# A change to a kernel

A Trainium2 kernel in Tile. Each change is traced through the code before it is run; then its result is given, and at the end why.

## The inputs

From the reference program:

~~~python
kernel_name = 'mk_flamingo_gated_d4_seqx_r4_d1a5c8'
~~~

The reference program's inputs, by name, type and shape:

~~~text
x: float32 [2, 1024, 256]
ctx_1024: float32 [2, 64, 256]
fside_BxS2_0: float32 [2, 64]
mask_BxSxS2_ik1: int32 [2, 1024, 64]
g_xattn: float32 [4]
g_ffn: float32 [4]
L0_xattn_Wq: float32 [256, 256]
L0_xattn_Wk: float32 [256, 256]
L0_xattn_Wv: float32 [256, 256]
L0_xattn_Wo: float32 [256, 256]
L0_ffn_Wg: float32 [8, 256]
L0_ffn_W1: float32 [8, 256, 1024]
L0_ffn_b1: float32 [8, 1024]
L0_ffn_W2: float32 [8, 1024, 256]
L0_ffn_b2: float32 [8, 256]
L1_xattn_Wq: float32 [256, 256]
L1_xattn_Wk: float32 [256, 256]
L1_xattn_Wv: float32 [256, 256]
L1_xattn_Wo: float32 [256, 256]
L1_ffn_ln1_w: float32 [256]
L1_ffn_ln2_w: float32 [256]
L1_ffn_Wq: float32 [256, 256]
L1_ffn_bq: float32 [256]
L1_ffn_Wk: float32 [256, 64]
L1_ffn_bk: float32 [64]
L1_ffn_Wv: float32 [256, 64]
L1_ffn_bv: float32 [64]
L1_ffn_qn_w: float32 [16]
L1_ffn_kn_w: float32 [16]
L1_ffn_Wg: float32 [16, 16]
L1_ffn_bg: float32 [16]
L1_ffn_Wo: float32 [256, 256]
L1_ffn_bo: float32 [256]
L1_ffn_Wr: float32 [256, 8]
L1_ffn_br: float32 [8]
L1_ffn_W1: float32 [8, 256, 1024]
L1_ffn_b1: float32 [8, 1024]
L1_ffn_W2: float32 [8, 512, 256]
L1_ffn_b2: float32 [8, 256]
L2_xattn_Wq: float32 [256, 256]
L2_xattn_bq: float32 [256]
L2_xattn_Wk: float32 [256, 256]
L2_xattn_bk: float32 [256]
L2_xattn_Wv: float32 [256, 256]
L2_xattn_bv: float32 [256]
L2_ffn_weight_q: int8 [256, 256]
L2_ffn_weight_scale: float32 [256]
L2_ffn_bias: float32 [256]
L3_xattn_ln_media_w: float32 [256]
L3_xattn_ln_media_b: float32 [256]
L3_xattn_ln_lat_w: float32 [256]
L3_xattn_ln_lat_b: float32 [256]
L3_xattn_Wq: float32 [256, 512]
L3_xattn_Wk: float32 [256, 512]
L3_xattn_Wv: float32 [256, 512]
L3_xattn_Wout: float32 [512, 256]
L3_ffn_gate_w: float32 [16, 256]
L3_ffn_w1: float32 [16, 128, 256]
L3_ffn_w2: float32 [16, 256, 128]
L3_ffn_sfc1: float32 [512, 256]
L3_ffn_sfc2: float32 [512, 256]
L3_ffn_sfc3: float32 [256, 512]
~~~

## The kernel

This version passes the check below. Parts that the changes do not touch are left out, as marked.

~~~python
# ... lines 1 to 4 stand in the diff
from concourse import mybir
from concourse.bass import ts
# ... lines 7 to 12 stand in the diff
ALU = mybir.AluOpType
AX = mybir.AxisListType
P = 128
B, S, D = 2, 1024, 256
T = B * S
NT = T // P
SB = S // P
DC = D // P
L = 64
NG = T // 512
E0, H0 = 8, 1024
C0 = int(round(2 * T * 1.05 / E0))
CP0 = 540
E1, H1 = 8, 512
NQ, NKV, HD = 16, 4, 16
E3, H3, S3 = 16, 128, 512
H3X, D3X = 8, 64
MAGIC = 12582912.0
class Net:
    def __init__(self, ctx, tc, a, out):
# ... lines 33 to 39 stand in the diff
        c = self.const
        self.x = [c.tile([P, D], F32, tag=f"x{i}", name=f"x{i}") for i in range(NT)]
        for i in range(NT):
            nc.sync.dma_start(out=self.x[i], in_=a["x"][ts(i, P), :])
        self.ctxT = c.tile([P, DC, B, 2, L], F32, tag="ctxT", name="ctxT")
        nc.sync.dma_start(
            out=self.ctxT.rearrange("p c b j l -> p c (b j l)"),
            in_=a["ctxT"].rearrange("(c p) n -> p c n", p=P),
        )
        self.ident = c.tile([P, P], F32, tag="ident", name="ident")
        make_identity(nc, self.ident)
        self.ones = c.tile([P, P], F32, tag="ones", name="ones")
        nc.gpsimd.memset(self.ones, 1.0)
        self.bm = c.tile([P, 8], F32, tag="bm", name="bm")
        nc.sync.dma_start(out=self.bm, in_=a["head_mask"])
        self.hm = c.tile([P, 2], F32, tag="hm", name="hm")
        nc.gpsimd.memset(self.hm, 0.0)
        nc.gpsimd.memset(self.hm[0:64, 0:1], 1.0)
        nc.gpsimd.memset(self.hm[64:128, 1:2], 1.0)
        g = c.tile([P, 8], F32, tag="g", name="g")
        nc.sync.dma_start(out=g[:, 0:4], in_=a["g_xattn"].partition_broadcast(P))
# ... lines 61 to 70 stand in the diff
            self.nc.vector.tensor_copy(out, in_)
        else:
            self.nc.scalar.copy(out, in_)
    def load_w(self, pool, name, cols, tag=None, eng=None):
        src = self.a[name]
        k = src.shape[0] // P
        w = pool.tile([P, k, cols], F32, tag=tag or name, name=name)
        (eng or self.nc.sync).dma_start(out=w, in_=src.rearrange("(k p) c -> p k c", p=P))
        return w
# ... lines 80 to 83 left out
    def rsqrt(self, out, in_, eps, scale=1.0):
# ... lines 85 to 87 left out
        nc.vector.reciprocal(out, out)
    def layernorm(self, src, dst, n):
# ... lines 90 to 97 left out
        for i in range(n):
            nc.vector.tensor_scalar(
                dst[i], src[i], mv[:, i, 0:1], rstd[:, i : i + 1], ALU.subtract, ALU.mult
            )
    def transposed(self, src, dst, n, evac=None):
        nc = self.nc
        for g in range(0, n, 4):
            m = min(4, n - g)
            for c in range(DC):
                t = self.ps("tr")
                for j in range(m):
                    nc.tensor.transpose(t[:, ts(j, P)], src[g + j][:, ts(c, P)], self.ident)
                o = dst[:, c, g * P : (g + m) * P]
                if evac is None:
                    self.evac(o, t[:, : m * P])
                else:
                    evac(o, t[:, : m * P], c)
    def project_T(self, w, xT, dst, scale=None, bias=None):
        nc = self.nc
        kc = w.shape[1]
        for m in range(w.shape[2] // P):
            for t0 in range(0, dst.shape[2], 512):
# ... lines 120 to 127 left out
                if bias is not None:
                    nc.vector.tensor_scalar(
                        o, p[:, :n], bias[:, m : m + 1], 1.0 if scale is None else scale,
# ... lines 131 to 134 left out
                else:
                    self.evac(o, p[:, :n])
    @staticmethod
    def overlapped(items, *stages):
        items = list(items)
        n = len(stages)
        for k in range(len(items) + n - 1):
            for j in range(n):
                if 0 <= k - j < len(items):
                    items[k - j] = stages[j](*items[k - j])
# ... lines 145 to 148 left out
    def first_max(self, pool, v, rev, oh):
# ... lines 150 to 152 left out
        nc.vector.tensor_reduce(mx, v, AX.X, ALU.max)
        pri = pool.tile([P, n, e], F32, tag="fm_pri", name="fm_pri")
        nc.vector.tensor_tensor(pri, v, mx[:, :, None].to_broadcast([P, n, e]), ALU.is_equal)
        nc.vector.tensor_tensor(pri, pri, rev[:, None, :].to_broadcast([P, n, e]), ALU.mult)
        pm = pool.tile([P, n], F32, tag="fm_pm", name="fm_pm")
        nc.vector.tensor_reduce(pm, pri, AX.X, ALU.max)
        nc.vector.tensor_tensor(oh, pri, pm[:, :, None].to_broadcast([P, n, e]), ALU.is_equal)
# ... lines 160 to 166 left out
    def ctx_kv(self, pool, wk, wv, bk=None, bv=None):
# ... lines 168 to 170 left out
        for c in range(DC):
# ... lines 172 to 178 left out
            kT = pool.tile([P, B, L], F32, tag="kT", name="kT", bufs=2)
            src = p[:, : B * L].rearrange("p (b l) -> p b l", b=B)
            if bk is None:
                nc.vector.tensor_copy(kT, src)
            else:
                nc.vector.tensor_scalar(kT, src, bk[:, c : c + 1], None, ALU.add)
            for b in range(B):
                nc.vector.tensor_tensor(
                    kbd[:, c, b], kT[:, b, None, :].to_broadcast([P, 8, L]),
                    self.bm[:, :, None].to_broadcast([P, 8, L]), ALU.mult,
                )
        for b in range(B):
# ... lines 191 to 201 left out
            nc.vector.tensor_tensor(
                vblk[:, b, :, :, 0:16], v.rearrange("p (q j c) -> p q j c", q=8, j=2),
                self.hm[:, None, :, None].to_broadcast([P, 8, 2, 16]), ALU.mult,
            )
            nc.vector.tensor_copy(
                vblk[:, b, :, :, 16], self.hm[:, None, :].to_broadcast([P, 8, 2])
            )
        return kbd, vblk
    def attn_tail(self, pool, i, po, wo, gate, some=None):
        nc = self.nc
        po = po[:, :272].rearrange("p (h c) -> p h c", c=17)
        r = pool.tile([P, 16], F32, tag="rden", name="rden", bufs=3)
        if some is None:
            nc.vector.reciprocal(r, po[:, :, 16])
        else:
            nc.vector.tensor_scalar(r, po[:, :, 16], some, None, ALU.mult)
            nc.vector.reciprocal(r, r)
            nc.vector.tensor_scalar(r, r, some, None, ALU.mult)
        o = pool.tile([P, D], F32, tag="o", name="o", bufs=3)
        nc.vector.tensor_tensor(
            o.rearrange("p (h c) -> p h c", c=16), po[:, :, 0:16],
            r[:, :, None].to_broadcast([P, 16, 16]), ALU.mult,
# ... lines 224 to 227 left out
        t = self.ps("ot")
        for c in range(DC):
            nc.tensor.transpose(t[:, ts(c, P)], o[:, ts(c, P)], self.ident)
        oT = pool.tile([P, D], F32, tag="oT", name="oT", bufs=3)
        nc.scalar.copy(oT, t[:, :D])
        y = self.ps("wo")
        for c in range(DC):
            nc.tensor.matmul(y[:, :D], oT[:, ts(c, P)], wo[:, c, :], start=c == 0, stop=c == DC - 1)
        self.add_gated(i, y[:, :D], gate)
    def ln_T(self, pool, keep=None):
# ... lines 238 to 240 left out
        xnT = pool.tile([P, DC, T], F32, tag="xnT", name="xnT")
# ... lines 242 to 244 left out
    def l0_xattn(self):
        nc, tc = self.nc, self.tc
        with ExitStack() as es:
            pool = es.enter_context(tc.tile_pool(name="l0x", bufs=1))
            wq, wk, wv, wo = (
                self.load_w(pool, f"L0_xattn_W{k}T", D, tag=f"w{k}") for k in "qkvo"
# ... lines 251 to 254 left out
            qT = pool.tile([P, DC, T], F32, tag="qT", name="qT")
            self.project_T(wq, xnT, qT, scale=D**-0.5)
            for b in range(B):
                es_, vz = [], []
                for p in range(8):
                    s = self.psA("s")
                    for h in range(2):
                        nc.tensor.matmul(
                            s[:, ts(h, 512)],
                            kbd[:, p // 4, b, 2 * (p % 4) : 2 * (p % 4) + 2, :].rearrange("p h l -> p (h l)"),
                            qT[:, p // 4, b * S + h * 512 : b * S + (h + 1) * 512],
                            start=True, stop=True,
                        )
                    nm = pool.tile([P, 1], F32, tag="nm", name="nm", bufs=4)
                    nc.vector.tensor_reduce(nm, s, AX.X, ALU.max, negate=True)
                    e = pool.tile([P, S], F32, tag="e", name="e", bufs=10)
                    z = pool.tile([P, 1], F32, tag="z", name="z", bufs=4)
                    nc.scalar.activation(e, s, AF.Exp, bias=nm, accum_out=z)
                    nc.vector.reciprocal(z, z)
# ... lines 274 to 277 left out
                    es_.append(e)
                    vz.append(v)
                for t in range(SB):
                    po = self.ps("po")
                    for p in range(8):
                        nc.tensor.matmul(
                            po[:, ts(p, 34)], es_[p][:, ts(t, P)], vz[p], start=True, stop=True
                        )
                    self.attn_tail(pool, b * SB + t, po, wo, 0)
    def ctx_attn(self, pool, qT, kbd, vblk, wo, gate, bias_row=None, masks=None, some=None):
        nc = self.nc
        def scores(i):
            b = i // SB
            s = self.psA("s")
            for c in range(DC):
                nc.tensor.matmul(
                    s[:, ts(c, 512)], qT[:, c, ts(i, P)],
                    kbd[:, c, b].rearrange("p h l -> p (h l)"),
                    start=True, stop=bias_row is None,
                )
                if bias_row is not None:
                    nc.tensor.matmul(
                        s[:, ts(c, 512)], self.ones[0:1, :], bias_row[0:1, b, :],
                        start=False, stop=True,
                    )
            s3 = s.rearrange("p (h l) -> p h l", l=L)
            e = pool.tile([P, 16, L], F32, tag="e", name="e", bufs=3)
            src = s3
            if masks is not None:
                nc.vector.tensor_tensor(
                    e, s3, masks[:, i, None, :].to_broadcast([P, 16, L]), ALU.add
                )
                src = e
            mx = pool.tile([P, 16], F32, tag="mx", name="mx", bufs=3)
            nc.vector.tensor_reduce(mx, src, AX.X, ALU.max)
            nc.vector.tensor_tensor(
                e, src, mx[:, :, None].to_broadcast([P, 16, L]), ALU.subtract
            )
            ef = e.rearrange("p h l -> p (h l)")
            nc.scalar.activation(ef, ef, AF.Exp)
            return i, ef
        def values(i, ef):
            b = i // SB
            eT = pool.tile([P, 8, P], F32, tag="eT", name="eT", bufs=2)
            for g in range(2):
                t = self.ps("et")
                for j in range(4):
                    nc.tensor.transpose(t[:, ts(j, P)], ef[:, ts(4 * g + j, P)], self.ident)
                o = eT[:, 4 * g : 4 * g + 4, :].rearrange("p j q -> p (j q)")
                (nc.scalar.copy if g else nc.vector.tensor_copy)(o, t)
            po = self.ps("po")
            for p in range(8):
                nc.tensor.matmul(
                    po[:, ts(p, 34)], eT[:, p, :], vblk[:, b, p].rearrange("p j c -> p (j c)"),
                    start=True, stop=True,
                )
            self.attn_tail(pool, i, po, wo, gate, None if some is None else some[:, i : i + 1])
        self.overlapped([(i,) for i in range(NT)], scores, values)
    def l1_xattn(self):
        with self.tc.tile_pool(name="l1x", bufs=1) as pool:
            wq, wk, wv, wo = (
                self.load_w(pool, f"L1_xattn_W{k}T", D, tag=f"w{k}") for k in "qkvo"
            )
            bias = pool.tile([1, B, 8 * L], F32, tag="bias", name="bias")
            self.nc.sync.dma_start(out=bias, in_=self.a["bias_rows"][None, :, :])
            kbd, vblk = self.ctx_kv(pool, wk, wv)
            xnT = self.ln_T(pool)
            qT = pool.tile([P, DC, T], F32, tag="qT", name="qT")
            self.project_T(wq, xnT, qT, scale=0.25)
            self.ctx_attn(pool, qT, kbd, vblk, wo, 1, bias_row=bias)
    def l2_xattn(self):
        nc = self.nc
        with self.tc.tile_pool(name="l2x", bufs=1) as pool:
            wq, wk, wv = (self.load_w(pool, f"L2_xattn_W{k}T", D, tag=f"w{k}") for k in "qkv")
# ... lines 352 to 359 left out
            nc.vector.tensor_scalar(mask, mi, 1.0, -1.0e30, ALU.is_equal, ALU.mult)
            some = pool.tile([P, NT], F32, tag="some", name="some")
            nc.vector.tensor_reduce(some, mask, AX.X, ALU.max)
# ... lines 363 to 365 left out
            qT = pool.tile([P, DC, T], F32, tag="qT", name="qT")
            self.project_T(wq, xnT, qT, scale=D**-0.5, bias=bq)
            self.ctx_attn(pool, qT, kbd, vblk, None, 2, masks=mask, some=some)
    def l0_ffn(self):
        nc, tc, a = self.nc, self.tc, self.a
        NB = 2 * NT
        rows = E0 * CP0
        disp = self.dram.tile([rows + 2 * T, D], F32, tag="disp", name="disp")
        ybuf = self.dram.tile([rows, D], F32, tag="ybuf", name="ybuf")
        with ExitStack() as es:
            pool = es.enter_context(tc.tile_pool(name="l0f", bufs=1))
            wp = es.enter_context(tc.tile_pool(name="l0w", bufs=2))
            zero = pool.tile([P, rows * D // P // 4], F32, tag="zero", name="zero")
            nc.gpsimd.memset(zero, 0.0)
            flat = disp[0:rows, :].rearrange("r d -> (r d)").rearrange("(p f) -> p f", p=P)
# ... lines 381 to 388 left out
            back = pool.tile([P, NB], I32, tag="back", name="back")
            with tc.tile_pool(name="l0r", bufs=1) as rp:
                xn = [rp.tile([P, D], F32, tag=f"xn{i}", name=f"xn{i}") for i in range(NT)]
                xnT = self.ln_T(rp, xn)
                self.l0_route(rp, xnT, wg, keep, slot, back)
                for j in range(NB):
                    nc.gpsimd.indirect_dma_start(
                        out=disp[:, :],
                        out_offset=bass.IndirectOffsetOnAxis(ap=slot[:, j : j + 1], axis=0),
# ... lines 398 to 400 left out
            HC = H0 // P
# ... lines 402 to 404 left out
            for e in range(E0):
# ... lines 406 to 416 left out
                last = CP0 - full * P
                nc.sync.dma_start(
                    out=xe[:last, full, :], in_=disp[e * CP0 + full * P : (e + 1) * CP0, :]
                )
                xeT = wp.tile([P, DC, CP0], F32, tag="xeT", name="xeT")
                for c in range(DC):
                    t = self.psA("xt")
                    for n, (r, m) in enumerate(tiles):
                        nc.tensor.transpose(
                            t[:, r : r + m], xe[:m, n, ts(c, P)], self.ident[:m, :m]
                        )
                    self.evac(xeT[:, c, :], t[:, :CP0])
                hT = wp.tile([P, HC, CP0], F32, tag="hT", name="hT")
                for hc in range(HC):
                    p = self.psA("h")
# ... lines 432 to 439 left out
                    nc.scalar.activation(
                        hT[:, hc, :].rearrange("p (u n) -> p u n", u=2), p2[:, :, :half],
                        AF.Gelu, bias=b1[:, e, hc : hc + 1],
                    )
                y = wp.tile([P, len(tiles), D], F32, tag="y", name="y")
                for n, (r, m) in enumerate(tiles):
                    p = self.ps("yp")
                    for hc in range(HC):
                        nc.tensor.matmul(
                            p[:m, :D], hT[:, hc, r : r + m], w2[:, hc, :],
# ... lines 450 to 456 left out
                nc.sync.dma_start(
                    out=ybuf[e * CP0 + full * P : (e + 1) * CP0, :], in_=y[:last, full, :]
                )
            for j in range(NB):
                yt = pool.tile([P, D], F32, tag="yt", name="yt", bufs=6)
                nc.gpsimd.indirect_dma_start(
                    out=yt, out_offset=None, in_=ybuf[:, :],
                    in_offset=bass.IndirectOffsetOnAxis(ap=back[:, j : j + 1], axis=0),
# ... lines 465 to 469 left out
    def l0_route(self, pool, xnT, wg, keep, slot, back):
        nc = self.nc
        NB = 2 * NT
# ... lines 473 to 480 left out
        nc.vector.tensor_reduce(mx, lg, AX.X, ALU.max)
        gt = pool.tile(G, F32, tag="gt", name="gt")
        nc.vector.tensor_tensor(gt, lg, mx[:, :, None].to_broadcast(G), ALU.subtract)
        nc.scalar.activation(gt, gt, AF.Exp)
        sm = pool.tile([P, NT], F32, tag="sm", name="sm")
        nc.vector.tensor_reduce(sm, gt, AX.X, ALU.add)
        nc.vector.reciprocal(sm, sm)
        nc.vector.tensor_tensor(gt, gt, sm[:, :, None].to_broadcast(G), ALU.mult)
# ... lines 489 to 502 left out
        acc = pool.tile([P, NB, E0], F32, tag="acc0", name="acc0")
        af = acc.rearrange("p j e -> p (j e)")
        nc.vector.memset(acc[:, 0, :], 0.0)
        nc.vector.tensor_copy(af[:, E0:], total[:, : (NB - 1) * E0])
        sh = 1
        while sh < NB:
            nxt = pool.tile([P, NB, E0], F32, tag=f"acc{sh}", name=f"acc{sh}")
            nc.vector.tensor_copy(nxt[:, :sh, :], acc[:, :sh, :])
            nc.vector.tensor_tensor(nxt[:, sh:, :], acc[:, sh:, :], acc[:, : NB - sh, :], ALU.add)
            acc = nxt
            sh *= 2
        cnt = pool.tile([P, NB, E0], F32, tag="cnt", name="cnt")
        cf = cnt.rearrange("p j e -> p (j e)")
        nc.vector.tensor_tensor(cf, within, acc.rearrange("p j e -> p (j e)"), ALU.add)
        nc.vector.tensor_tensor(cf, cf, ohf, ALU.mult)
        pos = pool.tile([P, NB], F32, tag="pos", name="pos")
        nc.vector.tensor_reduce(pos, cnt, AX.X, ALU.add)
        nc.vector.tensor_tensor(cnt, oh, rev[:, None, :].to_broadcast([P, NB, E0]), ALU.mult)
        base = pool.tile([P, NB], F32, tag="base", name="base")
        nc.vector.tensor_reduce(base, cnt, AX.X, ALU.add)
# ... lines 523 to 527 left out
        nc.gpsimd.iota(spare_i, pattern=[[P, NB]], base=E0 * CP0, channel_multiplier=1)
# ... lines 529 to 531 left out
        nc.vector.tensor_tensor(f, f, spare, ALU.subtract)
# ... lines 533 to 537 left out
        nc.vector.tensor_copy(back, pos)
        nc.vector.tensor_tensor(keep, keep, fits, ALU.mult)
        nc.vector.tensor_scalar(keep, keep, self.tg[:, 4:5], None, ALU.mult)
    def rms_T(self, pool, src, w, dst, rows=None):
        nc = self.nc
        ss = self.stat.tile([P, NT], F32, tag="ss", name="ss")
        for i in range(NT):
            sq = pool.tile([P, D], F32, tag="sq", name="sq", bufs=2)
            nc.scalar.activation(sq, src[i], AF.Square, accum_out=ss[:, i : i + 1])
# ... lines 547 to 549 left out
        for i in range(NT):
            h = pool.tile([P, D], F32, tag="hn", name="hn", bufs=6)
            nc.vector.tensor_scalar(h, src[i], r[:, i : i + 1], None, ALU.mult)
            if rows is not None:
                nc.sync.dma_start(out=rows[ts(i, P), :], in_=h)
            hn.append(h)
        self.transposed(
            hn, dst, NT,
            evac=lambda o, p, c: nc.vector.tensor_scalar(o, p, w[:, c : c + 1], None, ALU.mult),
        )
    def l1_ffn(self):
        nc, tc, a = self.nc, self.tc, self.a
        with ExitStack() as es:
            pool = es.enter_context(tc.tile_pool(name="l1f", bufs=1))
# ... lines 564 to 567 left out
            nc.sync.dma_start(out=ln2, in_=a["L1_ffn_ln2_w"])
            self.layernorm(self.x, u, NT)
            self.l1_attention(u, ln1)
            self.l1_experts(u, ln2)
    def l1_attention(self, u, ln1):
        nc, tc, a = self.nc, self.tc, self.a
        NH = NQ + NKV
        with ExitStack() as es:
            pool = es.enter_context(tc.tile_pool(name="l1a", bufs=1))
# ... lines 577 to 582 stand in the diff
            nc.sync.dma_start(out=wgbd, in_=a["L1_ffn_WgBD"])
            bg = pool.tile([P, 1], F32, tag="bg", name="bg")
# ... lines 585 to 664 stand in the diff
                    o = oT[:, c, ts(g, 512)]
                    nc.tensor.matmul(p, wgbd, o, start=True, stop=True)
                    sg = pool.tile([P, 512], F32, tag="sg", name="sg", bufs=2)
                    nc.scalar.activation(sg, p, AF.Sigmoid, bias=bg)
                    nc.vector.tensor_tensor(o, o, sg, ALU.mult)
            for i in range(NT):
                p = self.ps("wo")
                for c in range(DC):
                    nc.tensor.matmul(
                        p[:, :D], oT[:, c, ts(i, P)], wo[:, c, :], start=c == 0, stop=c == DC - 1
                    )
# ... lines 676 to 682 stand in the diff
        for k in range(DC):
            nc.tensor.matmul(
                p[:, :384], hT[:, k, ts(i, P)], wqkv[:, k, :], start=k == 0, stop=k == DC - 1
            )
# ... lines 687 to 693 stand in the diff
        t = pool.tile([P, NH, HD], F32, tag="t", name="t", bufs=2)
        x1, x2 = qk[:, :, :HF], qk[:, :, HF:]
        nc.vector.tensor_tensor(r[:, :, :HF], x1, cos, ALU.mult)
        nc.vector.tensor_tensor(t[:, :, :HF], x2, sin, ALU.mult)
        nc.vector.tensor_tensor(r[:, :, HF:], x1, sin, ALU.mult)
        nc.vector.tensor_tensor(t[:, :, HF:], x2, cos, ALU.mult)
        nc.vector.tensor_tensor(r[:, :, :HF], r[:, :, :HF], t[:, :, :HF], ALU.subtract)
        nc.vector.tensor_tensor(r[:, :, HF:], r[:, :, HF:], t[:, :, HF:], ALU.add)
        nc.scalar.activation(t, r, AF.Square)
        ss = pool.tile([P, NH], F32, tag="ssh", name="ssh", bufs=2)
# ... lines 704 to 731 stand in the diff
        ti = pool.tile([P, n], I32, tag=tag + "i", name=tag + "i")
        nc.gpsimd.iota(ti, pattern=[[step, n]], base=base, channel_multiplier=mult)
        tf = pool.tile([P, n], F32, tag=tag, name=tag)
        nc.vector.tensor_copy(tf, ti)
        return tf
    def floor128(self, pool, v, n, tag):
        nc = self.nc
        f = pool.tile([P, n], F32, tag=tag, name=tag)
        nc.vector.tensor_scalar(f, v, 1.0 / P, 1.0 / 256 - 0.5, ALU.mult, ALU.add)
        nc.vector.tensor_scalar(f, f, MAGIC, None, ALU.add)
        nc.vector.tensor_scalar(f, f, MAGIC, None, ALU.subtract)
        return f
    def sort_tiles(self, pool, oh, ns):
# ... lines 745 to 755 left out
        acc, sh = tot, 1
        while sh < nb:
            nxt = pool.tile([P, nb, ne], F32, tag=f"acc{sh}", name=f"acc{sh}")
            nc.vector.tensor_copy(nxt[:, :sh, :], acc[:, :sh, :])
            nc.vector.tensor_tensor(nxt[:, sh:, :], acc[:, sh:, :], acc[:, : nb - sh, :], ALU.add)
            acc, sh = nxt, sh * 2
        cnt = pool.tile([P, nb, ne], F32, tag="cnt", name="cnt")
        nc.vector.tensor_tensor(cnt, acc, tot, ALU.subtract)
        cf = cnt.rearrange("p j e -> p (j e)")
        nc.vector.tensor_tensor(cf, within, cf, ALU.add)
        nc.vector.tensor_tensor(cf, cf, ohf, ALU.mult)
        pos = pool.tile([P, nb], F32, tag="pos", name="pos")
        nc.vector.tensor_reduce(pos, cnt, AX.X, ALU.add)
        n = pool.tile([P, ne], F32, tag="n_e", name="n_e")
        nc.vector.tensor_scalar(n, acc[:, nb - 1, :], float(P - 1), None, ALU.add)
        nt = self.floor128(pool, n, ne, "nt_e")
        end, sh = nt, 1
# ... lines 773 to 778 left out
        nc.vector.tensor_tensor(base, end, nt, ALU.subtract)
# ... lines 780 to 782 left out
        nc.vector.tensor_tensor(cnt, oh, base[:, None, :].to_broadcast([P, nb, ne]), ALU.mult)
        ta = pool.tile([P, nb], F32, tag="slot_a", name="slot_a")
        nc.vector.tensor_reduce(ta, cnt, AX.X, ALU.add)
# ... lines 786 to 789 left out
        nc.vector.tensor_tensor(
            ohb, ib[:, None, :].to_broadcast([P, nb, P]), b[:, :, None].to_broadcast([P, nb, P]),
# ... lines 792 to 794 left out
        nc.vector.tensor_tensor(
            oha, ia[:, None, :].to_broadcast([P, nb, ns]),
            ta[:, :, None].to_broadcast([P, nb, ns]), ALU.is_equal,
# ... lines 798 to 801 left out
        jb = self.iota(pool, nb, step=P, tag="jb")
        nc.vector.tensor_tensor(
            ids[:, :, 1, :], oha, jb[:, :, None].to_broadcast([P, nb, ns]), ALU.mult
# ... lines 805 to 819 left out
        own = self.iota(pool, ns, step=P, base=nb * P, mult=1, tag="own")
# ... lines 821 to 825 left out
        nc.vector.tensor_tensor(
            le, end[:, None, :].to_broadcast([P, ns, ne]),
            ia[:, :, None].to_broadcast([P, ns, ne]), ALU.is_le,
        )
        ef = pool.tile([P, ns], F32, tag="ef", name="ef")
        nc.vector.tensor_reduce(ef, le, AX.X, ALU.add)
# ... lines 832 to 835 left out
    def l1_experts(self, u, ln2):
# ... lines 837 to 839 left out
        hbuf = self.dram.tile([T, D], F32, tag="hbuf", name="hbuf")
        ybuf = self.dram.tile([T + NS * P, D], F32, tag="ybuf1", name="ybuf1")
        with ExitStack() as es:
            pool = es.enter_context(tc.tile_pool(name="l1e", bufs=1))
# ... lines 844 to 858 left out
            with tc.tile_pool(name="l1r", bufs=1) as rp:
                hT = rp.tile([P, DC, T], F32, tag="hT", name="hT")
                self.rms_T(rp, u, ln2, hT, hbuf)
# ... lines 862 to 864 left out
                for i in range(NT):
                    for k in range(DC):
                        nc.tensor.matmul(
                            lg[:, i, :], hT[:, k, ts(i, P)], wr[:, k, :],
# ... lines 869 to 871 left out
                nc.vector.tensor_tensor(lb, lg, br[:, None, :].to_broadcast([P, NT, E1]), ALU.add)
# ... lines 873 to 877 left out
            pool = es.enter_context(tc.tile_pool(name="l1t", bufs=1))
            b2 = pool.tile([P, E1 * D], F32, tag="b2", name="b2")
            nc.sync.dma_start(out=b2, in_=a["L1_ffn_b2"].partition_broadcast(P))
            def gather(s):
                xg = pool.tile([P, D], F32, tag="xg", name="xg", bufs=4)
                nc.gpsimd.indirect_dma_start(
                    out=xg, out_offset=None, in_=hbuf[:, :],
                    in_offset=bass.IndirectOffsetOnAxis(ap=gi[:, s : s + 1], axis=0),
                )
                return s, xg
            def up(s, xg):
                t = self.ps("xt")
                for c in range(DC):
                    nc.tensor.transpose(t[:, ts(c, P)], xg[:, ts(c, P)], self.ident)
                xT = pool.tile([P, DC, P], F32, tag="xT", name="xT", bufs=2)
                nc.vector.tensor_tensor(
                    xT, t[:, :D].rearrange("p (c q) -> p c q", c=DC),
                    ln2[:, :, None].to_broadcast([P, DC, P]), ALU.mult,
                )
                e = nc.tensor.value_load(ei[0:1, s : s + 1], min_val=0, max_val=E1 - 1)
                p = self.psA("up")
                for w in (1, 0):
                    for k in range(DC):
                        nc.tensor.matmul(
                            p[:, ts(w, H1)], xT[:, k, :], w1[:, k, bass.ds(e * (2 * H1) + w * H1, H1)],
# ... lines 903 to 907 left out
                nc.vector.tensor_tensor(
                    ub[:, H1:], p[:, H1:], b1[:, bass.ds(ev * (2 * H1) + H1, H1)], ALU.add
                )
                nc.scalar.activation(sg, ub[:, H1:], AF.Sigmoid)
                nc.vector.tensor_tensor(
                    ub[:, :H1], p[:, :H1], b1[:, bass.ds(ev * (2 * H1), H1)], ALU.add
# ... lines 914 to 916 left out
            def down(s, ub, e, ev):
                t = self.ps("at")
                for f in range(FC):
                    nc.tensor.transpose(t[:, ts(f, P)], ub[:, ts(f, P)], self.ident)
                aT = pool.tile([P, FC, P], F32, tag="aT", name="aT", bufs=2)
                nc.scalar.copy(aT.rearrange("p f q -> p (f q)"), t)
                y = self.ps("y")
                for f in range(FC):
                    nc.tensor.matmul(
                        y[:, :D], aT[:, f, :], w2[:, f, bass.ds(e * D, D)],
# ... lines 927 to 929 left out
                nc.vector.tensor_tensor(yo, y[:, :D], b2[:, bass.ds(ev * D, D)], ALU.add)
                nc.gpsimd.indirect_dma_start(
                    out=ybuf[:, :],
                    out_offset=bass.IndirectOffsetOnAxis(ap=si[:, s : s + 1], axis=0),
# ... lines 934 to 936 left out
            self.overlapped([(s,) for s in range(NS)], gather, lambda s, xg: (s, xg), up, down)
# ... lines 938 to 944 left out
    def l2_ffn(self):
        nc, a = self.nc, self.a
        with self.tc.tile_pool(name="l2f", bufs=1) as pool:
# ... lines 948 to 952 left out
            bias = self.load_bc(pool, "L2_ffn_bias", D)
            identb = pool.tile([P, P], BF16, tag="identb", name="identb")
            nc.vector.tensor_copy(identb, self.ident)
# ... lines 956 to 958 left out
            for i in range(NT):
                nc.vector.tensor_reduce(
                    xs[:, i : i + 1], xn[i], AX.X, ALU.max, apply_absolute_value=True
# ... lines 962 to 964 left out
            nc.vector.reciprocal(rx, xs)
            xqT = pool.tile([P, DC, T], BF16, tag="xqT", name="xqT")
            xq = []
            for i in range(NT):
                t = pool.tile([P, D], F32, tag="qt", name="qt", bufs=3)
                nc.vector.tensor_scalar(t, xn[i], rx[:, i : i + 1], MAGIC, ALU.mult, ALU.add)
                nc.vector.tensor_scalar(t, t, MAGIC, -128.0, ALU.subtract, ALU.max)
                q = pool.tile([P, D], BF16, tag="xq", name="xq", bufs=6)
                nc.vector.tensor_scalar(q, t, 127.0, None, ALU.min)
                xq.append(q)
                if i % 4 < 3:
                    continue
                for c in range(DC):
                    tp = self.ps("qtr", BF16)
                    for j in range(4):
                        nc.tensor.transpose(tp[:, ts(j, P)], xq[i - 3 + j][:, ts(c, P)], identb)
                    self.evac(xqT[:, c, (i - 3) * P : (i + 1) * P], tp[:, :512])
            for i in range(NT):
                p = self.ps("acc")
# ... lines 984 to 991 left out
                nc.vector.tensor_tensor(y, y, bias, ALU.add)
                self.add_gated(i, y, 6)
    def l3_xattn(self):
        nc, tc, a = self.nc, self.tc, self.a
        KM = S // P
        with ExitStack() as es:
            pool = es.enter_context(tc.tile_pool(name="l3x", bufs=1))
# ... lines 999 to 1005 left out
            nc.sync.dma_start(out=cx, in_=a["ctx"])
            cn = pool.tile([P, D], F32, tag="cn", name="cn")
            self.layernorm([cx], [cn], 1)
            cT = pool.tile([P, DC, P], F32, tag="cT", name="cT")
            self.transposed(
                [cn], cT, 1,
                evac=lambda o, p, c: nc.vector.tensor_scalar(
# ... lines 1013 to 1015 left out
            zT = pool.tile([P, DC, T], F32, tag="zT", name="zT")
            with tc.tile_pool(name="l3z", bufs=1) as zp:
                for g in range(NG):
# ... lines 1019 to 1021 left out
                    self.transposed(
                        xn, zT[:, :, ts(g, 512)], 4,
                        evac=lambda o, p, c: nc.vector.tensor_scalar(
# ... lines 1025 to 1029 left out
            for b in range(B):
                zb = zT[:, :, b * S : (b + 1) * S]
                cb = cT[:, :, b * L : (b + 1) * L]
                qT = pool.tile([P, 4, S], F32, tag="qT", name="qT")
                self.project_T(wq, zb, qT, scale=D3X**-0.5)
                kT = pool.tile([P, 4, S], F32, tag="kT", name="kT")
# ... lines 1036 to 1059 left out
    def l3_scores(self, pool, t, c, qT, kT, kcb):
# ... lines 1061 to 1071 left out
        nm = pool.tile([P, 2, 2], F32, tag="nm", name="nm", bufs=4)
# ... lines 1073 to 1077 left out
        rs = pool.tile([P, 2, 2], F32, tag="rs", name="rs", bufs=4)
# ... lines 1079 to 1083 left out
        for h in range(2):
            nc.scalar.activation(
                e[h][:, S:], sc[:, h, :], AF.Exp, bias=m[:, h : h + 1],
                accum_out=rs[:, 1, h : h + 1],
# ... lines 1088 to 1094 left out
    def l3_turn(self, pool, e, t):
# ... lines 1096 to 1099 left out
                pool.tile([P, KM + 1, 256], F32, tag="eT", name="eT", bufs=4) for _ in range(2)
            ]
        for h in range(2):
            eT = self.l3_eT[h]
            for g in range(0, KM, 4):
                p = self.ps("et")
# ... lines 1106 to 1113 left out
    def l3_values(self, pool, b, g, c, t, eT, v, wo):
# ... lines 1115 to 1119 left out
            self.l3_oT = pool.tile([P, 4, 256], F32, tag="oT", name="oT", bufs=2)
        oT = self.l3_oT
        po = self.ps("po")
# ... lines 1123 to 1147 left out
    def l3_ffn(self, w):
        nc, tc = self.nc, self.tc
        SC = S3 // P
        with ExitStack() as es:
# ... lines 1152 to 1196 left out
            for g in range(NG):
                x = xT[:, :, ts(g, 512)]
                hT = pool.tile([P, E3 + SC, 512], F32, tag="hT", name="hT")
# ... lines 1200 to 1236 left out
def build(tc, a, out):
    with ExitStack() as ctx:
# ... lines 1239 to 1245 left out
        with tc.tile_pool(name="l3w", bufs=1) as pool:
# ... lines 1247 to 1305 left out
        for k, (shape, dtype) in shapes.items()
# ... lines 1307 to 1317 left out
~~~

## The check

Each version is built for the chip and then run in the instruction-level simulator with its race detector on. The run must end, and the outputs must be finite and agree with the reference within bounds. A version can fail by a data race, a semaphore race, a deadlock, NaN or inf, wrong values, a read of memory that it has not written, or a refusal by the build. The simulator fills memory that was never written with NaN and refuses most reads of bytes that still belong to an earlier tile. Tile gives a tile its slot at its first write; tiles of one tag take their slots in the order in which the code first writes them, while other ready work may be reordered; a deadlock over slots is found when the kernel is built.

## Change 1, to the kernel above

~~~diff
--- before.py
+++ after.py
@@ -1,4 +1,5 @@
 from contextlib import ExitStack
+from functools import partial
 import numpy as np
 import concourse.bass as bass
 import concourse.tile as tile
@@ -7,6 +8,7 @@
 from concourse.masks import make_causal_mask, make_identity, make_upper_triangular
 F32 = mybir.dt.float32
 BF16 = mybir.dt.bfloat16
+F32R = mybir.dt.float32r
 I32 = mybir.dt.int32
 I8 = mybir.dt.int8
 AF = mybir.ActivationFunctionType
@@ -33,7 +35,9 @@
         self.tc, self.nc, self.a, self.out = tc, tc.nc, a, out
         nc = self.nc
         self.const = ctx.enter_context(tc.tile_pool(name="const", bufs=1))
-        self.psum = ctx.enter_context(tc.tile_pool(name="psum", bufs=1, space=bass.MemoryType.PSUM))
+        self.psum_stack = ctx.enter_context(ExitStack())
+        self.psum = None
+        self.banks()
         self.dram = ctx.enter_context(tc.tile_pool(name="dram", bufs=1, space=bass.MemoryType.DRAM))
         self.stat = ctx.enter_context(tc.tile_pool(name="stat", bufs=2))
         self.flip = 0
@@ -61,10 +65,21 @@
         nc.sync.dma_start(out=g[:, 4:8], in_=a["g_ffn"].partition_broadcast(P))
         self.tg = c.tile([P, 8], F32, tag="tg", name="tg")
         nc.scalar.activation(self.tg, g, AF.Tanh)
+    def banks(self, s=4, A=2):
+        self.psum_stack.close()
+        self.nps, self.npA = s, A
+        self.psum = self.psum_stack.enter_context(
+            self.tc.tile_pool(name="psum", bufs=1, space=bass.MemoryType.PSUM)
+        )
     def ps(self, name, dtype=F32):
-        return self.psum.tile([P, 512 if dtype == F32 else 1024], dtype, tag="s", name=name, bufs=4)
+        return self.psum.tile(
+            [P, 512 if dtype == F32 else 1024], dtype, tag="s", name=name, bufs=self.nps
+        )
     def psA(self, name):
-        return self.psum.tile([P, 1024], F32, tag="A", name=name, bufs=2)
+        return self.psum.tile([P, 1024], F32, tag="A", name=name, bufs=self.npA)
+    def split(self, eng, x, hi, lo):
+        eng.tensor_copy(hi, x)
+        eng.tensor_tensor(lo, x, hi.bitcast(F32), ALU.subtract)
     def evac(self, out, in_):
         self.flip ^= 1
         if self.flip:
@@ -577,6 +592,9 @@
             wqkv = self.load_w(pool, "L1_ffn_Wqkv", 384)
             bqkv = self.load_bc(pool, "L1_ffn_bqkv", 384)
             wqk = self.load_bc(pool, "L1_ffn_qkn_w", NH * HD)
+            nc.vector.tensor_scalar(
+                wqk[:, : NQ * HD], wqk[:, : NQ * HD], HD**-0.5, None, ALU.mult
+            )
             wo = self.load_w(pool, "L1_ffn_Wo", D)
             bo = self.load_bc(pool, "L1_ffn_bo", D)
             wgbd = pool.tile([P, P], F32, tag="wgbd", name="wgbd")
@@ -585,80 +603,180 @@
             nc.sync.dma_start(out=bg, in_=a["L1_ffn_bg"])
             rope = pool.tile([P, 2, SB, HD // 2], F32, tag="rope", name="rope")
             nc.sync.dma_start(out=rope, in_=a["rope"].rearrange("u (i p) d -> p u i d", p=P))
-            causal = pool.tile([P, P], F32, tag="causal", name="causal")
-            make_causal_mask(nc, causal, -1e30)
-            qT = pool.tile([P, 4, T], F32, tag="qT", name="qT")
-            kT = pool.tile([P, NKV, T], F32, tag="kT", name="kT")
-            gm = pool.tile([P, NKV], F32, tag="gm", name="gm")
-            nc.gpsimd.memset(gm, 0.0)
-            for kv in range(NKV):
-                nc.gpsimd.memset(gm[32 * kv : 32 * kv + 32, kv : kv + 1], 1.0)
-            v = [pool.tile([P, NKV * HD], F32, tag=f"v{i}", name=f"v{i}") for i in range(NT)]
+            identb = pool.tile([P, P], BF16, tag="identb", name="identb")
+            nc.vector.tensor_copy(identb, self.ident)
+            causal = pool.tile([P, P], BF16, tag="causal", name="causal")
+            causalT = pool.tile([P, 4, P], BF16, tag="causalT", name="causalT")
             oT = pool.tile([P, DC, T], F32, tag="oT", name="oT")
+            rows = [pool.tile([P, (NQ + NKV) * HD], F32, tag=f"qk{i}", name=f"qk{i}") for i in range(NT)]
+            v = pool.tile([P, NT, NKV, 32], F32, tag="v", name="v")
+            nc.gpsimd.memset(v, 0.0)
+            nc.gpsimd.memset(v[:, :, :, HD : HD + 1], 1.0)
             with tc.tile_pool(name="l1q", bufs=1) as qp:
+                cf = qp.tile([P, P], F32, tag="cf", name="cf")
+                make_causal_mask(nc, cf, -1e30)
+                nc.vector.tensor_copy(causal, cf)
+                t = self.ps("cT")
+                nc.tensor.transpose(t[:, :P], cf, self.ident)
+                nc.vector.tensor_copy(causalT, t[:, None, :P].to_broadcast([P, 4, P]))
                 hT = qp.tile([P, DC, T], F32, tag="hT", name="hT")
                 self.rms_T(qp, u, ln1, hT)
                 for i in range(NT):
-                    self.l1_qkv(qp, i, hT, wqkv, bqkv, wqk, rope, gm, qT, kT, v[i])
-            acc = {}
-            def scores(i, h):
+                    self.l1_qkv(qp, i, hT, wqkv, bqkv, wqk, rope, rows[i], v[:, i])
+            self.banks(s=3, A=0)
+            ap = es.enter_context(tc.tile_pool(name="l1s", bufs=1))
+            kT = ap.tile([66, NKV, T], F32R, tag="kT", name="kT")
+            nc.gpsimd.memset(kT[64:66], 1.0)
+            def stack(i):
+                r = rows[i].rearrange("p (h c) -> p h c", c=HD)
+                q, k = r[:, :NQ, :], r[:, NQ:, :]
+                qs = ap.tile([P, NQ, 2, 2, HD], F32R, tag="qs", name="qs", bufs=2)
+                ks = ap.tile([P, NKV, 2, 2, HD], F32R, tag="ks", name="ks", bufs=2)
+                qb = q[:, :, None, :].to_broadcast([P, NQ, 2, HD])
+                self.split(nc.gpsimd, qb, qs[:, :, 0], qs[:, :, 1])
+                kb = k[:, :, None, :].to_broadcast([P, NKV, 2, HD])
+                self.split(nc.gpsimd, kb, ks[:, :, :, 0], ks[:, :, :, 1])
+                qT = ap.tile([66, NQ, P], F32R, tag="qT", name="qT", bufs=4)
+                nc.gpsimd.memset(qT[64:66], 0.0)
+                qf = qs.bitcast(F32).rearrange("p h a b c -> p (h a b c)")
+                for g in range(2):
+                    t = self.ps("tq")
+                    for j in range(4):
+                        nc.tensor.transpose(t[:, ts(j, P)], qf[:, ts(4 * g + j, P)], self.ident)
+                    t = t.rearrange("p (j q) -> p j q", j=4)
+                    o = qT[0:64, 8 * g : 8 * g + 8, :].rearrange("p (j w) q -> p w j q", w=2)
+                    for w in range(2):
+                        self.evac(o[:, w], t[64 * w : 64 * w + 64])
+                kf = ks.bitcast(F32).rearrange("p h a b c -> p (h a b c)")
+                t = self.ps("tk")
+                for j in range(2):
+                    nc.tensor.transpose(t[:, ts(j, P)], kf[:, ts(j, P)], self.ident)
+                t = t[:, : 2 * P].rearrange("p (j q) -> p j q", j=2)
+                o = kT[0:64, :, ts(i, P)].rearrange("p (j w) q -> p w j q", w=2)
+                for w in range(2):
+                    self.evac(o[:, w], t[64 * w : 64 * w + 64])
+                return qT
+            def greatest(i, qT):
                 b, qt = divmod(i, SB)
-                nk = qt + 1
-                kv, j = divmod(h, 4)
-                if h == 0:
-                    acc["rs"] = pool.tile([P, NQ], F32, tag="rs", name="rs", bufs=3)
-                rs = acc["rs"]
-                s = self.psA("s")
-                for k0 in range(0, nk * P, 512):
-                    n = min(512, nk * P - k0)
+                n = (qt + 1) * P
+                parts = []
+                for k0 in range(0, n, 512):
+                    parts.append((k0, min(512, n - k0)))
+                nm = ap.tile([P, len(parts), NQ], F32, tag="nm", name="nm", bufs=2)
+                def step(u, k0, m, h0, nh):
+                    s = self.ps("s")
+                    for j in range(nh):
+                        o = s[:, j * m : (j + 1) * m]
+                        nc.tensor.matmul(
+                            o, qT[:, h0 + j, :], kT[:, (h0 + j) // 4, b * S + k0 : b * S + k0 + m],
+                            start=True, stop=k0 + m < n,
+                        )
+                        if k0 + m == n:
+                            nc.tensor.matmul(o[:, m - P :], identb, causal, start=False, stop=True)
+                    nc.vector.tensor_reduce(
+                        nm[:, u, h0 : h0 + nh], s[:, : nh * m].rearrange("p (h k) -> p h k", h=nh),
+                        AX.X, ALU.max, negate=True,
+                    )
+                def last():
+                    g = nm[:, 0, :]
+                    if len(parts) > 1:
+                        g = ap.tile([P, NQ], F32, tag="nmin", name="nmin", bufs=2)
+                        nc.vector.tensor_tensor(g, nm[:, 0, :], nm[:, 1, :], ALU.min)
+                    ms = ap.tile([P, 2, NQ], F32R, tag="ms", name="ms", bufs=2)
+                    self.split(nc.vector, g, ms[:, 0], ms[:, 1])
+                    t = self.ps("tm")
+                    nc.tensor.transpose(
+                        t[: 2 * NQ, :P], ms.bitcast(F32).rearrange("p w h -> p (w h)"), self.ident
+                    )
+                    mT = ap.tile([2 * NQ, P], F32, tag="mT", name="mT", bufs=2)
+                    nc.vector.tensor_copy(mT, t[: 2 * NQ, :P])
+                    for w in range(2):
+                        nc.gpsimd.dma_start(out=qT[64 + w : 65 + w, :, :], in_=mT[ts(w, NQ), :])
+                steps = []
+                for u, (k0, m) in enumerate(parts):
+                    nh = 512 // m
+                    for h0 in range(0, NQ, nh):
+                        steps.append(partial(step, u, k0, m, h0, min(nh, NQ - h0)))
+                return steps + [last]
+            def scores(i, kt, qT):
+                b, qt = divmod(i, SB)
+                eT = ap.tile([P, NKV, 512], F32, tag="eT", name="eT", bufs=3)
+                for kv in range(NKV):
+                    s = self.psum.tile([P, 512], F32, tag="sT", name="sT", bufs=4)
                     nc.tensor.matmul(
-                        s[:, k0 : k0 + n], qT[:, j, ts(i, P)],
-                        kT[:, kv, b * S + k0 : b * S + k0 + n],
-                        start=True, stop=k0 + n < nk * P,
-                    )
-                nc.tensor.matmul(s[:, ts(qt, P)], self.ident, causal, start=False, stop=True)
-                nm = pool.tile([P, 1], F32, tag="nm", name="nm", bufs=4)
-                nc.vector.tensor_reduce(nm, s[:, : nk * P], AX.X, ALU.max, negate=True)
-                e = pool.tile([P, S], F32, tag="e", name="e", bufs=3)
-                nc.scalar.activation(
-                    e[:, : nk * P], s[:, : nk * P], AF.Exp, bias=nm, accum_out=rs[:, h : h + 1]
-                )
-                return i, h, e, rs
-            def turn(i, h, e, rs):
-                nk = i % SB + 1
-                eT = pool.tile([P, SB, P], F32, tag="eT", name="eT", bufs=3)
-                for g in range(0, nk, 4):
-                    m = min(4, nk - g)
-                    t = self.ps("et")
-                    for q in range(m):
-                        nc.tensor.transpose(t[:, ts(q, P)], e[:, ts(g + q, P)], self.ident)
-                    self.evac(eT[:, g : g + m, :].rearrange("p k q -> p (k q)"), t[:, : m * P])
-                return i, h, eT, rs
-            def values(i, h, eT, rs):
+                        s, kT[:, kv, b * S + kt * P : b * S + (kt + 1) * P],
+                        qT[:, 4 * kv : 4 * kv + 4, :], start=True, stop=kt < qt,
+                    )
+                    if kt == qt:
+                        nc.tensor.matmul(
+                            s, identb, causalT.rearrange("p j q -> p (j q)"), start=False, stop=True
+                        )
+                    nc.scalar.activation(eT[:, kv, :], s, AF.Exp)
+                return eT
+            state = {}
+            def values(i, kt, eT):
                 b, qt = divmod(i, SB)
-                nk = qt + 1
-                if h == 0:
-                    acc["po"] = self.ps("po")
-                po = acc["po"]
-                for k in range(nk):
+                if kt == 0:
+                    state["po"] = self.psum.tile([P, 512], F32, tag="po", name="po")
+                po = state["po"]
+                for kv in range(NKV):
                     nc.tensor.matmul(
-                        po[:, ts(h, HD)], eT[:, k, :], v[b * SB + k][:, ts(h // 4, HD)],
-                        start=k == 0, stop=k == nk - 1,
-                    )
-                if h < NQ - 1:
-                    return
-                nc.vector.reciprocal(rs, rs)
-                o = pool.tile([P, D], F32, tag="o", name="o", bufs=2)
-                nc.vector.tensor_tensor(
-                    o.rearrange("p (h c) -> p h c", c=HD),
-                    po[:, :D].rearrange("p (h c) -> p h c", c=HD),
-                    rs[:, :, None].to_broadcast([P, NQ, HD]), ALU.mult,
-                )
-                t = self.ps("ot")
-                for c in range(DC):
-                    nc.tensor.transpose(t[:, ts(c, P)], o[:, ts(c, P)], self.ident)
-                self.evac(oT[:, :, ts(i, P)], t[:, :D].rearrange("p (c q) -> p c q", c=DC))
-            self.overlapped([(i, h) for i in range(NT) for h in range(NQ)], scores, turn, values)
+                        po[32 * kv : 32 * kv + 32, :], v[:, b * SB + kt, kv, :], eT[:, kv, :],
+                        start=kt == 0, stop=kt == qt,
+                    )
+                if kt < qt:
+                    return []
+                pT = ap.tile([P, 512], F32, tag="pT", name="pT", bufs=2)
+                nc.scalar.copy(pT, po)
+                def turn():
+                    t = self.ps("pq")
+                    for j in range(4):
+                        nc.tensor.transpose(t[:, ts(j, P)], pT[:, ts(j, P)], self.ident)
+                    t = t.rearrange("p (j k c) -> p k j c", j=4, k=NKV)
+                    r = ap.tile([P, NKV, 4], F32, tag="r", name="r", bufs=2)
+                    nc.vector.reciprocal(r, t[:, :, :, HD])
+                    o = ap.tile([P, D], F32, tag="o", name="o", bufs=2)
+                    nc.vector.tensor_tensor(
+                        o.rearrange("p (k j c) -> p k j c", k=NKV, j=4), t[:, :, :, :HD],
+                        r[:, :, :, None].to_broadcast([P, NKV, 4, HD]), ALU.mult,
+                    )
+                    state["o"] = o
+                def back():
+                    t = self.ps("ot")
+                    for c in range(DC):
+                        nc.tensor.transpose(t[:, ts(c, P)], state["o"][:, ts(c, P)], self.ident)
+                    nc.scalar.copy(oT[:, :, ts(i, P)], t[:, :D].rearrange("p (c q) -> p c q", c=DC))
+                return [turn, back]
+            AHEAD = 2
+            with tc.manual_schedule(engines={mybir.EngineType.PE}):
+                qs_, todo, held, tail = {}, [], None, []
+                for i in range(AHEAD):
+                    qs_[i] = stack(i)
+                    for f in greatest(i, qs_[i]):
+                        f()
+                qs_[AHEAD] = stack(AHEAD)
+                for i in range(NT):
+                    todo += greatest(i + AHEAD, qs_[i + AHEAD]) if i + AHEAD < NT else []
+                    n = i % SB + 1
+                    for kt in range(n):
+                        eT = scores(i, kt, qs_[i])
+                        if kt == n // 2 and i + AHEAD + 1 < NT:
+                            qs_[i + AHEAD + 1] = stack(i + AHEAD + 1)
+                        m = -(-len(todo) // (n - kt))
+                        now, todo = todo[:m], todo[m:]
+                        for f in now[: m // 2]:
+                            f()
+                        if tail:
+                            tail.pop(0)()
+                        if held:
+                            tail += values(*held)
+                        held = (i, kt, eT)
+                        for f in now[m // 2 :]:
+                            f()
+                tail += values(*held)
+                for f in tail:
+                    f()
+            self.banks()
             for g in range(NG):
                 for c in range(DC):
                     p = self.ps("gate")
@@ -676,7 +794,7 @@
                 y = pool.tile([P, D], F32, tag="y", name="y", bufs=2)
                 nc.vector.tensor_tensor(y, p[:, :D], bo, ALU.add)
                 nc.vector.tensor_tensor(u[i], u[i], y, ALU.add)
-    def l1_qkv(self, pool, i, hT, wqkv, bqkv, wqk, rope, gm, qT, kT, v):
+    def l1_qkv(self, pool, i, hT, wqkv, bqkv, wqk, rope, rows, v):
         nc = self.nc
         NH, HF = NQ + NKV, HD // 2
         p = self.ps("qkv")
@@ -687,7 +805,10 @@
         n = NH * HD
         qk = pool.tile([P, NH, HD], F32, tag="qk", name="qk", bufs=2)
         nc.vector.tensor_tensor(qk.rearrange("p h c -> p (h c)"), p[:, :n], bqkv[:, :n], ALU.add)
-        nc.vector.tensor_tensor(v, p[:, n:384], bqkv[:, n:384], ALU.add)
+        nc.vector.tensor_tensor(
+            v[:, :, :HD], p[:, n:384].rearrange("p (k c) -> p k c", k=NKV),
+            bqkv[:, n:384].rearrange("p (k c) -> p k c", k=NKV), ALU.add,
+        )
         cos = rope[:, 0, i % SB, None, :].to_broadcast([P, NH, HF])
         sin = rope[:, 1, i % SB, None, :].to_broadcast([P, NH, HF])
         r = pool.tile([P, NH, HD], F32, tag="r", name="r", bufs=2)
@@ -704,28 +825,8 @@
         nc.vector.tensor_reduce(ss, t, AX.X, ALU.add)
         self.rsqrt(ss, ss, 1e-6, 1.0 / HD)
         nc.vector.tensor_tensor(r, r, ss[:, :, None].to_broadcast([P, NH, HD]), ALU.mult)
-        pad = pool.tile([P, 5, NKV, 32], F32, tag="pad", name="pad", bufs=2)
-        nc.gpsimd.memset(pad, 0.0)
         nc.vector.scalar_tensor_tensor(
-            r.rearrange("p h c -> p (h c)"), r.rearrange("p h c -> p (h c)"), 1.0, wqk,
-            ALU.mult, ALU.mult,
-        )
-        nc.vector.tensor_scalar(
-            pad[:, 0:4, :, :HD].rearrange("p j k c -> p k j c"),
-            r[:, :NQ, :].rearrange("p (k j) c -> p k j c", k=NKV), HD**-0.5, None, ALU.mult,
-        )
-        nc.vector.tensor_copy(pad[:, 4, :, :HD], r[:, NQ:, :])
-        tq = self.ps("tq")
-        for j in range(4):
-            nc.tensor.transpose(
-                tq[:, ts(j, P)], pad[:, j].rearrange("p k c -> p (k c)"), self.ident
-            )
-        self.evac(qT[:, :, ts(i, P)], tq.rearrange("p (j t) -> p j t", j=4))
-        tk = self.ps("tk")
-        nc.tensor.transpose(tk[:, :P], pad[:, 4].rearrange("p k c -> p (k c)"), self.ident)
-        nc.vector.tensor_tensor(
-            kT[:, :, ts(i, P)], tk[:, None, :P].to_broadcast([P, NKV, P]),
-            gm[:, :, None].to_broadcast([P, NKV, P]), ALU.mult,
+            rows, r.rearrange("p h c -> p (h c)"), 1.0, wqk, ALU.mult, ALU.mult
         )
     def iota(self, pool, n, step=1, base=0, mult=0, tag="iota"):
         nc = self.nc
~~~

### Trace

1. Inventory, in diff order.
- Imports `partial`; adds `F32R`.
- `banks` closes and reopens the PSUM pool. `ps` and `psA` take their counts from it. `split` writes hi and lo parts.
- `wqk` q columns are prescaled by `HD**-0.5`.
- `l1_attention` is rewritten: `identb`, bf16 `causal` and `causalT`, `rows`, padded `v`, F32R `kT`/`qT`, functions `stack`, `greatest`, `scores`, `values`, `turn`, `back`, and a fixed PE order. New PSUM tags are `sT` and `po`.
- `l1_qkv` loses its padding and transposes, and writes `rows` and `v[:, :, :HD]`.

2. PSUM banks. By default `s=4, A=2` takes 4 + 2·2 = 8 banks. In attention `banks(s=3, A=0)` gives 3 for `s`, 4 for `sT` and 1 for `po`, again 8. Is `psA` called with zero buffers? None of `stack`, `greatest`, `scores`, `values`, `turn`, `back` calls it, and `self.banks()` precedes the gate loop. The count fits.

3. SBUF at the peak of `l1_attention`, in bytes. Constants are about 19584. `u` with its norms is about 16448. `l1a` is 62752, led by rows 20480, oT 16384, v 8192 and sg 4096. `l1s` is 108288: kT 32768, qs 8192, ks 2048, qT 32768, eT 24576, mT 1024, pT 4096, o 2048, and 768 of small tiles. The sum is 207072 against about 208 KiB. `stat` comes on top; its printed tile is 64 bytes per slot and others are left out. The `l1q` pool has closed by then. It appears to fit, with about 5.8 KiB to spare before the unprinted `stat` tiles.

4. The split product. `qs[:, :, 0]` holds hi for both b, and `qs[:, :, 1]` holds lo, so a q head is (hi,hi,lo,lo). `ks[:, :, :, 0]` holds hi for both a, so k is (hi,lo,hi,lo). The 64 row products sum to (qh+ql)(kh+kl). Each `lo` reads `hi` after its write, an edge Tile records. GpSimd reads only SBUF here, so its lack of PSUM access is not touched.

5. Transposed layout. Chunk 4g+j has 128 columns, heads 8g+2j and 8g+2j+1. Output partitions 64w..64w+63 go to `o[:, w]`, head 8g+2j+w, shape [64,4,128] on both sides. For k, chunk j holds heads 2j and 2j+1, which matches `(j w)`. Vector and Scalar read separate halves of one bank; Tile's bank tracking orders even that pair.

6. Rows 64 and 65. Are they read before being written? `nc.gpsimd.memset(kT[64:66], 1.0)` precedes all use, and each `qT[64:66]` is zeroed in `stack`. `greatest` therefore multiplies 0 by 1. Then `last` DMAs minus the maximum (hi, lo) into those rows, after those reads by tracked WAR. `scores` then gets q·k − max. The DMA goes from F32 to F32R, a cast, and the Trainium skill's DMA page allows a cast only on the GpSimd path; `nc.gpsimd.dma_start` is that path. Its sides are [1,16,128] and [16,128], 2048 elements each in the same order. Whether the builder takes the extra unit dimension, or an F32R memset, is not printed.

7. Mask and flags in `greatest`. For i=0, n=128, m=128, nh=4: each j starts its columns, then adds the causal matmul before the next start. The bank-wide clearing of bits cannot harm a finished group. For qt=4, n=640: parts (0,512) and (512,128). The first has nh=1 and stop=True; the second has nh=4 and masks the last 128 columns. For qt=7 both parts are 512 and `o[:, 384:]` is masked. Every `nm` element is written, and `min` of negated maxima is right.

8. `scores` and `values`. `sT` is [k, 4·q]; `causalT` is the transposed mask, four copies, so orientation agrees. `po[32*kv : 32*kv+32]` accumulates over kt in four separate quadrants. Does start of kv=1 clear kv=0? The Trainium skill's PSUM page puts the zero region at bank × written quadrants, so no. `v` is zeroed, has 1.0 in column 16, and its first 16 columns come from `l1_qkv`; all 128 po rows get written. After transposition column 16 is the denominator, and output head 4k+j matches q head 4kv+j.

9. Order and slots. Before the loop: stack 0, greatest 0, stack 1, greatest 1, stack 2. At i=0, greatest(2) is queued and `kt == n // 2` = 0 runs stack(3): `qT` 0..3 are live, exactly four. At i=1, stack(4) comes at kt=1, needing `qT` 0, whose last score reads were at i=0. At i=7 (n=8), stack(10) comes at kt=4, and `qT` 6 is finished. Does all of `todo` run? At the last kt the ceiling divides by 1, so everything runs. The last tile has no greatest left.

10. `eT` with 3 slots: scores k+1 precede values k, so two are live. `po` has one slot: at i=9 kt=0, values(8,0) follows values(7,7), whose `pT` copy needs only PE work already issued. `tail` is then [back7, turn8, back8]; kt=1 pops back7 before turn8 replaces `state["o"]`. At i=10 kt=0 turn8 is popped, then values(9,1) asks for a `pT` slot; `pT` 7 was released by turn7. No cycle among PE, ACT and GpSimd appears: each `s` evacuation depends on earlier work only.

11. Removed parts. `gm`, `pad`, and the old `qT`, `kT` lose all their readers with them. The factor 0.25 moved from `pad` to `wqk`, multiplying q only, after normalization. Closing the PSUM pool while work is pending is covered by tile releases. `causal` is −1e30 in bf16, finite, and its exponential is 0, not NaN.

12. Forecast. The riskiest access is the late DMA into `qT[64 + w : 65 + w, :, :]`, closed by the tracked dependencies between the maximum's reads, that write and the scores two tiles later. No fault follows from printed lines. What remains open is the builder's acceptance of the F32R memsets, the unit-dimension DMA, and `manual_schedule`; a refusal would be the likeliest failure. A pass is expected.

Verdict before the run: it passes the check (chance of passing: 69 in 100).

### Result

The version was refused by the build.

~~~text
AssertionError: memset: ap has dtype dt.float32r, which MEMSET cannot write (the compiler back end fails NEFF generation with NCC_IXCG864, an ISA check); memset a float32 bitcast of the access pattern instead, ap.bitcast(dt.float32), which fills it with the constant's float32 bits (a float32r matmul truncates the low 12 mantissa bits of whatever the tile holds)
  line 1411, in program: build(tc, a, out)
  line 1344, in build: net.l1_ffn()
  line 585, in l1_ffn: self.l1_attention(u, ln1)
  line 629, in l1_attention: nc.gpsimd.memset(kT[64:66], 1.0)
~~~

## Trying a fix

Steps 6 and 12 of the trace left the F32R memsets open, and the build now refuses one. The message says that MEMSET cannot write dt.float32r and stops at line 629, `nc.gpsimd.memset(kT[64:66], 1.0)`. The change allocates `kT` as F32R, so the slice has that dtype. `nc.gpsimd.memset(qT[64:66], 0.0)` in `stack` has the same slip on the F32R `qT`, and would be reached next. A repair can fill the same rows through a float32 view, as the message advises. The tiles can stay F32R for the split matmuls, with the cure at the two fills. The low 12 mantissa bits of 1.0 and 0.0 are zero, so truncation changes neither. The other memsets printed in the change write F32 tiles.

~~~diff
--- before.py
+++ after.py
@@ -627,5 +627,5 @@
             ap = es.enter_context(tc.tile_pool(name="l1s", bufs=1))
             kT = ap.tile([66, NKV, T], F32R, tag="kT", name="kT")
-            nc.gpsimd.memset(kT[64:66], 1.0)
+            nc.gpsimd.memset(kT[64:66].bitcast(F32), 1.0)
             def stack(i):
                 r = rows[i].rearrange("p (h c) -> p h c", c=HD)
@@ -638,5 +638,5 @@
                 self.split(nc.gpsimd, kb, ks[:, :, :, 0], ks[:, :, :, 1])
                 qT = ap.tile([66, NQ, P], F32R, tag="qT", name="qT", bufs=4)
-                nc.gpsimd.memset(qT[64:66], 0.0)
+                nc.gpsimd.memset(qT[64:66].bitcast(F32), 0.0)
                 qf = qs.bitcast(F32).rearrange("p h a b c -> p (h a b c)")
                 for g in range(2):
~~~

Both fills now present float32 to MEMSET and write the same bytes, so the quoted refusal should go. The views add no tile and no space, and Tile should still tie them to `kT` and `qT`. The refusal came before `stack` was built, so it may have hidden a later one: the F32 to F32R DMA with its extra unit dimension, the mixed F32R and BF16 accumulation, or `manual_schedule`. A pass is more likely than not. Chance of passing: 72 in 100.

The patched version passed the check.

The pass confirms that both fills are accepted through a float32 view, and that the unit-dimension DMA, the mixed accumulation and `manual_schedule` trip nothing in this check; the patched version was not run on a chip. The patch cures the fault for the check, adds no order, and gives up no part of the change. No run tested either hunk alone, so the need for the one on `qT` rests on the message's rule. The printed change shows no third place to mend.

## Why change 1 failed

The rule comes from the message alone: a memset may not write a float32r access pattern, and a float32 bitcast of the same pattern is allowed. A slice keeps its tile's dtype, so retyping a tile also retypes every fill of its parts. Before the change, the memsets printed with their tiles, such as those on `gm` and `pad`, went to `F32` tiles, and that protected them.

On a chip. The build refuses this version, so no program exists and nothing reaches a chip.

The trace in hindsight. Step 6 quoted `nc.gpsimd.memset(kT[64:66], 1.0)`, settled rightly that the rows are written before they are read, and ended by saying that acceptance of "an F32R memset, is not printed". Step 12 repeated the doubt, named a refusal as the likeliest failure, and still forecast a pass; that forecast was wrong. Legality of a new dtype as a MEMSET destination was left open, not checked.

The printed code gave a hint: the change writes `hi.bitcast(F32)`, `qs.bitcast(F32)` and `ms.bitcast(F32)` where elementwise arithmetic or a transpose reads an `F32R` tile, yet both memsets take the tile bare. The hint is weak: the copies and the subtraction that write `hi`, `lo`, `qT` and `kT` take `F32R` tiles bare as well, and the patched version passed with them. A bare `F32R` destination is therefore not a fault in itself; that MEMSET refuses it needs knowledge of the builder.

The other builder doubts in step 12, the DMA with a unit dimension and `manual_schedule`, are untouched by the patch, and the patched version passed with them.

To carry over. When a change retypes a tile to float32r, check every memset on that tile or its slices: the builder refuses a float32r destination, and a float32 bitcast of the same access pattern is accepted.
